# Reordering of the late rank, slot, local-column and edge-weight steps on the Vector and Tensor engines in the edge-sort phase

A Trainium2 kernel in raw Bass, reviewed for correctness before it was run.

## The reference

~~~python
import numpy as np
import jax
import jax.numpy as jnp
def _softmax(x, axis=-1):
    return jax.nn.softmax(x, axis=axis)
def _gelu(x):
    return jax.nn.gelu(x, approximate=True)
def _silu(x):
    return jax.nn.silu(x)
def _sigmoid(x):
    return jax.nn.sigmoid(x)
def _layernorm(x, axis=-1, eps=1e-05):
    m = jnp.mean(x, axis=axis, keepdims=True)
    v = jnp.var(x, axis=axis, keepdims=True)
    return (x - m) / jnp.sqrt(v + eps)
def _scatter_add(tgt, idx, src, axis=0):
    return tgt.at[idx].add(src)
def _segment_sum(src, seg, n):
    return jax.ops.segment_sum(src, seg, n)
kernel_name = 'mk_gps_d1_gnn_r32_65b0d6'
def setup_inputs(seed: int=0):
    np.random.seed(seed)
    _w = jnp.asarray
    def _rec_inputs():
        import jax
        import jax.numpy as jnp
        _gk = jax.random.key(seed)
        x = -0.0002117 + 1 * jax.random.normal(jax.random.fold_in(_gk, 1), (3125, 256), jnp.float32)
        _s = jax.random.randint(jax.random.fold_in(_gk, 2), (25000,), 0, 3125, jnp.int32)
        _d = jax.random.randint(jax.random.fold_in(_gk, 3), (25000,), 0, 3125, jnp.int32)
        _loop = jnp.arange(3125, dtype=jnp.int32)
        src = jnp.concatenate([_s, _d, _loop])
        dst = jnp.concatenate([_d, _s, _loop])
        _o = jnp.argsort(dst, stable=True)
        src = src[_o]
        dst = dst[_o]
        edge_weight = jax.random.uniform(jax.random.fold_in(_gk, 12), (53125,), jnp.float32, 0.0, 1)
        return (x, src, dst, edge_weight)
    x, src, dst, edge_weight = _rec_inputs()
    def _L0_gnn_setup():
        import jax, jax.numpy as jnp
        import numpy as np
        N_NODES = 3125
        N_EDGES = 100000
        D_IN = 256
        D_OUT = 256
        key = jax.random.key(seed)
        k1, k2, k3, k4, k5 = jax.random.split(key, 5)
        X = jax.random.normal(k1, (N_NODES, D_IN), dtype=jnp.float32)
        edge_row = jax.random.randint(k2, (N_EDGES,), 0, N_NODES, dtype=jnp.int32)
        edge_col = jax.random.randint(k3, (N_EDGES,), 0, N_NODES, dtype=jnp.int32)
        edge_val = jax.random.uniform(k4, (N_EDGES,), dtype=jnp.float32)
        W = jax.random.normal(k5, (D_OUT, D_IN), dtype=jnp.float32) * (6.0 / (D_IN + D_OUT)) ** 0.5
        b = jnp.zeros((D_OUT,), dtype=jnp.float32)
        return {'X': X, 'edge_row': edge_row, 'edge_col': edge_col, 'edge_val': edge_val, 'W': W, 'b': b}
    _L0_gnn_all = _L0_gnn_setup()
    _L0_gnn_in = {k: v for k, v in _L0_gnn_all.items() if k in ('W', 'b')}
    del _L0_gnn_all
    def _L0_mix_setup():
        import jax, jax.numpy as jnp
        import numpy as np
        N, F, C, H = (32, 128, 256, 8)
        D = C // H
        EPS_ATTN = 1e-06
        EPS_LN = 1e-05
        def layer_norm(x, g, b):
            mu = jnp.mean(x, axis=-1, keepdims=True)
            var = jnp.var(x, axis=-1, keepdims=True)
            return (x - mu) * jax.lax.rsqrt(var + EPS_LN) * g + b
        key = jax.random.key(seed)
        ks = jax.random.split(key, 8)
        s = 1.0 / np.sqrt(C)
        return {'x': jax.random.normal(ks[0], (N, F, C), jnp.float32), 'Wqkv': jax.random.uniform(ks[1], (3 * C, C), jnp.float32, -s, s), 'ln1_g': jnp.ones((C,), jnp.float32), 'ln1_b': jnp.zeros((C,), jnp.float32), 'W1': jax.random.uniform(ks[2], (C, C), jnp.float32, -s, s), 'b1': jax.random.uniform(ks[3], (C,), jnp.float32, -s, s), 'W2': jax.random.uniform(ks[4], (C, C), jnp.float32, -s, s), 'b2': jax.random.uniform(ks[5], (C,), jnp.float32, -s, s), 'ln2_g': jnp.ones((C,), jnp.float32), 'ln2_b': jnp.zeros((C,), jnp.float32)}
    _L0_mix_all = _L0_mix_setup()
    _L0_mix_in = {k: v for k, v in _L0_mix_all.items() if k in ('Wqkv', 'ln1_g', 'ln1_b', 'W1', 'b1', 'W2', 'b2', 'ln2_g', 'ln2_b')}
    del _L0_mix_all
    def _L0_ffn_setup():
        import math
        import jax, jax.numpy as jnp
        import numpy as np
        CAPACITY_FACTOR = 1.25
        TOP_K = 2
        LN_EPS = 1e-05
        def _layer_norm(x, gamma, beta):
            mu = jnp.mean(x, axis=-1, keepdims=True)
            var = jnp.var(x, axis=-1, keepdims=True)
            return (x - mu) * jax.lax.rsqrt(var + LN_EPS) * gamma + beta
        key = jax.random.key(seed)
        ks = jax.random.split(key, 4)
        B, S, D, F, E = (8, 128, 256, 512, 8)
        x = jax.random.normal(ks[0], (B, S, D), dtype=jnp.float32)
        Wr = jax.random.normal(ks[1], (D, E), dtype=jnp.float32) / np.sqrt(D)
        br = jnp.zeros((E,), jnp.float32)
        W1 = jax.random.normal(ks[2], (E, D, F), dtype=jnp.float32) / np.sqrt(D)
        b1 = jnp.zeros((E, F), jnp.float32)
        W2 = jax.random.normal(ks[3], (E, F, D), dtype=jnp.float32) / np.sqrt(F)
        b2 = jnp.zeros((E, D), jnp.float32)
        gamma = jnp.ones((D,), jnp.float32)
        beta = jnp.zeros((D,), jnp.float32)
        return {'x': x, 'Wr': Wr, 'br': br, 'W1': W1, 'b1': b1, 'W2': W2, 'b2': b2, 'gamma': gamma, 'beta': beta}
    _L0_ffn_all = _L0_ffn_setup()
    _L0_ffn_in = {k: v for k, v in _L0_ffn_all.items() if k in ('Wr', 'br', 'W1', 'b1', 'W2', 'b2', 'gamma', 'beta')}
    del _L0_ffn_all
    return {'x': x, 'src': src, 'dst': dst, 'edge_weight': edge_weight, 'L0_gnn_W': _L0_gnn_in['W'], 'L0_gnn_b': _L0_gnn_in['b'], 'L0_mix_Wqkv': _L0_mix_in['Wqkv'], 'L0_mix_ln1_g': _L0_mix_in['ln1_g'], 'L0_mix_ln1_b': _L0_mix_in['ln1_b'], 'L0_mix_W1': _L0_mix_in['W1'], 'L0_mix_b1': _L0_mix_in['b1'], 'L0_mix_W2': _L0_mix_in['W2'], 'L0_mix_b2': _L0_mix_in['b2'], 'L0_mix_ln2_g': _L0_mix_in['ln2_g'], 'L0_mix_ln2_b': _L0_mix_in['ln2_b'], 'L0_ffn_Wr': _L0_ffn_in['Wr'], 'L0_ffn_br': _L0_ffn_in['br'], 'L0_ffn_W1': _L0_ffn_in['W1'], 'L0_ffn_b1': _L0_ffn_in['b1'], 'L0_ffn_W2': _L0_ffn_in['W2'], 'L0_ffn_b2': _L0_ffn_in['b2'], 'L0_ffn_gamma': _L0_ffn_in['gamma'], 'L0_ffn_beta': _L0_ffn_in['beta']}
def reference(x, src, dst, edge_weight, L0_gnn_W, L0_gnn_b, L0_mix_Wqkv, L0_mix_ln1_g, L0_mix_ln1_b, L0_mix_W1, L0_mix_b1, L0_mix_W2, L0_mix_b2, L0_mix_ln2_g, L0_mix_ln2_b, L0_ffn_Wr, L0_ffn_br, L0_ffn_W1, L0_ffn_b1, L0_ffn_W2, L0_ffn_b2, L0_ffn_gamma, L0_ffn_beta):
    import jax
    import jax.numpy as jnp
    def _L0_gnn_ref(X, edge_row, edge_col, edge_val, W, b):
        import jax, jax.numpy as jnp
        import numpy as np
        N_NODES = 3125
        N_EDGES = 100000
        D_IN = 256
        D_OUT = 256
        msgs = edge_val[:, None] * X[edge_col]
        h = jax.ops.segment_sum(msgs, edge_row, num_segments=N_NODES)
        return h @ W.T + b
    def _L0_mix_ref(x, Wqkv, ln1_g, ln1_b, W1, b1, W2, b2, ln2_g, ln2_b):
        import jax, jax.numpy as jnp
        import numpy as np
        N, F, C, H = (32, 128, 256, 8)
        D = C // H
        EPS_ATTN = 1e-06
        EPS_LN = 1e-05
        def layer_norm(x, g, b):
            mu = jnp.mean(x, axis=-1, keepdims=True)
            var = jnp.var(x, axis=-1, keepdims=True)
            return (x - mu) * jax.lax.rsqrt(var + EPS_LN) * g + b
        n, f, c = x.shape
        qkv = jnp.einsum('nfc,oc->nfo', x, Wqkv)
        q, k, v = jnp.split(qkv, 3, axis=-1)
        q = q.reshape(n, f, H, D)
        k = k.reshape(n, f, H, D)
        v = v.reshape(n, f, H, D)
        q = jax.nn.elu(q) + 1.0
        k = jax.nn.elu(k) + 1.0
        kv = jnp.einsum('nshd,nshm->nhmd', k, v)
        ksum = jnp.sum(k, axis=1)
        z = 1.0 / (jnp.einsum('nlhd,nhd->nlh', q, ksum) + EPS_ATTN)
        t = jnp.einsum('nlhd,nhmd,nlh->nlhm', q, kv, z)
        t = t.reshape(n, f, c)
        x1 = layer_norm(t + x, ln1_g, ln1_b)
        h = jax.nn.gelu(jnp.einsum('nfc,oc->nfo', x1, W1) + b1, approximate=False)
        y = jnp.einsum('nfc,oc->nfo', h, W2) + b2
        return layer_norm(y + x1, ln2_g, ln2_b)
    def _L0_ffn_ref(x, Wr, br, W1, b1, W2, b2, gamma, beta):
        import math
        import jax, jax.numpy as jnp
        import numpy as np
        CAPACITY_FACTOR = 1.25
        TOP_K = 2
        LN_EPS = 1e-05
        def _layer_norm(x, gamma, beta):
            mu = jnp.mean(x, axis=-1, keepdims=True)
            var = jnp.var(x, axis=-1, keepdims=True)
            return (x - mu) * jax.lax.rsqrt(var + LN_EPS) * gamma + beta
        B, S, D = x.shape
        E = Wr.shape[1]
        N = B * S
        K = TOP_K
        logits = jnp.mean(x, axis=1) @ Wr + br
        routing_weights = jax.nn.softmax(logits, axis=-1)
        capacity = float(math.ceil(N * CAPACITY_FACTOR / E))
        expected_loads = routing_weights.sum(axis=0) * (N / B)
        scale = jnp.where(expected_loads > capacity, capacity / expected_loads, 1.0)
        routing_weights = jax.nn.softmax(routing_weights * scale, axis=-1)
        rw_tok = jnp.broadcast_to(routing_weights[:, None, :], (B, S, E)).reshape(N, E)
        top_w, top_i = jax.lax.top_k(rw_tok, K)
        top_w = jax.nn.softmax(top_w, axis=-1)
        xf = x.reshape(N, D)
        h = jax.nn.gelu(jnp.einsum('nd,edf->enf', xf, W1) + b1[:, None, :], approximate=False)
        y = jnp.einsum('enf,efd->end', h, W2) + b2[:, None, :]
        w_dense = jnp.zeros((N, E), x.dtype).at[jnp.arange(N)[:, None], top_i].add(top_w)
        out = jnp.einsum('ne,end->nd', w_dense, y).reshape(B, S, D)
        out = _layer_norm(out + x, gamma, beta)
        return out
    xn = _layernorm(x, axis=-1)
    x = x + _L0_gnn_ref(xn, src, dst, edge_weight, L0_gnn_W, L0_gnn_b) + _L0_mix_ref(xn[None], L0_mix_Wqkv, L0_mix_ln1_g, L0_mix_ln1_b, L0_mix_W1, L0_mix_b1, L0_mix_W2, L0_mix_b2, L0_mix_ln2_g, L0_mix_ln2_b)[0]
    x = x + _L0_ffn_ref(_layernorm(x, axis=-1)[None], L0_ffn_Wr, L0_ffn_br, L0_ffn_W1, L0_ffn_b1, L0_ffn_W2, L0_ffn_b2, L0_ffn_gamma, L0_ffn_beta)[0]
    return x
_drawn_inputs = setup_inputs
def setup_inputs(seed=0):
    import zlib
    import numpy as np
    out = dict(_drawn_inputs(seed))
    spreads = {'L0_gnn_b': (0.0, 0.362),
     'L0_mix_ln1_g': (1.0, 0.2),
     'L0_mix_ln1_b': (0.0, 0.374),
     'L0_mix_ln2_g': (1.0, 0.2),
     'L0_mix_ln2_b': (0.0, 0.389),
     'L0_ffn_br': (0.0, 0.1),
     'L0_ffn_b1': (0.0, 0.8),
     'L0_ffn_b2': (0.0, 0.702),
     'L0_ffn_gamma': (1.0, 0.2),
     'L0_ffn_beta': (0.0, 0.446)}
    factors = {'L0_mix_Wqkv': 8.0, 'L0_mix_b1': 24.791, 'L0_mix_b2': 7.294, 'L0_ffn_Wr': 8.0}
    for name, (base, spread) in spreads.items():
        noise = np.random.default_rng([zlib.crc32(name.encode()), seed]).standard_normal(out[name].shape)
        drawn = base * np.exp(spread * noise) if base else spread * noise
        out[name] = jnp.asarray(drawn.astype(out[name].dtype))
    for name, factor in factors.items():
        out[name] = (out[name] * factor).astype(out[name].dtype)
    return out
~~~

## The kernel before

This version passed the check below.

Parts that the change does not touch are left out, as marked.

~~~python
import concourse.bass as bass
from concourse import mybir
from contextlib import ExitStack, contextmanager
def gps_layer_program(nc, x, row, col, weight, gnn_wT, gnn_b, qkv_wT, ln1_g, ln1_b, mix_w1T, mix_b1,
                      mix_w2T, mix_b2, ln2_g, ln2_b, router_w, router_b, exp_w1, exp_b1, exp_w2, exp_b2,
                      ffn_g, ffn_b, out, xg_dram):
    f32, bf16, i32, u32 = mybir.dt.float32, mybir.dt.bfloat16, mybir.dt.int32, mybir.dt.uint32
    f32r = mybir.dt.float32r
    ALU, ACT, AX = mybir.AluOpType, mybir.ActivationFunctionType, mybir.AxisListType
    P = 128
    N, C = out.shape
    TILES = x.shape[0] // P
    PAIRS = TILES // 2
    LAST = N - (TILES - 1) * P
    H, HD = 8, C // 8
    HH = H // 2
    CC = C // P
    EPS_ATTN, EPS_LN = 1e-6, 1e-5
    NE, FF = exp_w1.shape[0], exp_w1.shape[2]
    FJ = FF // P
    TOPK = 2
    CAPACITY = float(-(-N * 5 // (4 * NE)))
    EK = row.shape[1]
    GC = 13
    NG = EK // GC
    LC = 64
    assert NG * GC == EK and NG % 4 == 0 and TILES + GC + (TILES * (P - 1)) // P <= LC
    GS = 4
    SETS = NG // GS
    CH = GS * GC
    QS4, CQ = SETS // 2, 2 * CH
    assert CQ <= P and CH <= P // 2 and QS4 * TILES <= 512 and 2 * SETS * TILES + 2 * TILES <= 512 and NG // 2 * TILES <= 512
    HAND = 6
    HANDS = 3
    RC = HANDS * HAND
    ROUNDS = 2 * PAIRS
    GA = NG // QS4
    COLS_A = GA * GC + TILES - 1
    COLS = COLS_A + (NG - GA) * GC + TILES - 1
    BIDS = -(-COLS // RC)
    HANDS_A = COLS_A // HAND
    PER = HAND // 2
    PAIRS_A = HANDS_A * PER
    LATER = NG - GA
    assert GA == 8 and GA == 2 * GS and COLS_A % 2 == 0 and COLS % 2 == 0 and COLS <= 512
    VE = P + HH
    NH = TOPK * FJ
    BLK = 2 * P
    UPS = 4
    NBLK = N // BLK
    EARLY = PAIRS // 2
    assert NBLK == PAIRS and NBLK % 2 == 0 and NH == 8
    ctx = ExitStack()
    with ctx:
        def sb(name, shape, dt=f32):
            return scope.enter_context(nc.sbuf_tensor(name, shape, dt))
        def sem(name):
            return ctx.enter_context(nc.semaphore(name))
        scope = ctx
        X = sb("X", [P, TILES * C])
        XN = sb("XN", [P, TILES * C])
        XS = sb("XS", [P, 2, C])
        ST = sb("ST", [P, TILES * 6])
        MV = sb("MV", [P, TILES, 2])
        SD = sb("SD", [P, TILES])
        RS = sb("RS", [P, TILES])
        NM = sb("NM", [P, TILES])
        ROWC = sb("ROWC", [P, 5, C])
# ... lines 69 to 80 left out
        RW = sb("RW", [P, CC, NE])
        RB = sb("RB", [1, NE])
# ... lines 83 to 85 left out
        XT = sb("XT", [P, CC, 2, P])
        XGS = sb("XGS", [P, 2, 2, C])
        QKVW = sb("QKVW", [P, CC, 3 * C])
        GW = sb("GW", [P, CC, C])
        L1G = sb("L1G", [P, CC])
        L1B = sb("L1B", [P, CC])
        GNB = sb("GNB", [P, C])
# ... lines 93 to 97 left out
        BID = sb("BID", [1, BIDS, -(-RC // 4) * 4], i32)
        VX = sb("VX", [P, 2, CC, VE])
        ARENA = sb("ARENA", [P, 8464])
# ... lines 101 to 110 left out
        EBIGF, EE_AT, LB, DCB = arena(0, EK), EK, arena(2016, NG, TILES), arena(2816, NG, TILES)
        EE = arena(EE_AT, 2 * SETS, GS, TILES)
        OIB, ASB, LHB = arena(0, 2, GC, P), arena(3328, 2, GC, P), arena(6656, 2, GC, LC)
        RING, SEL = arena(0, RC, C), arena(4608, 2 * HAND, P)
        SW, SLO = arena(6144, COLS), arena(6144 + COLS, COLS)
        SPI, SLI, SIX = (arena(6144 + k * COLS, COLS).bitcast(i32) for k in (2, 3, 4))
        assert EE_AT + 2 * NG * TILES <= 2016 and 6144 + 5 * COLS <= 8464 and RC * C <= 4608
        scope = ctx.enter_context(ExitStack())
        EROW = sb("EROW", [P, EK], i32)
        ECOL = sb("ECOL", [P, EK], i32)
        EW = sb("EW", [P, EK])
        EBI = sb("EBI", [P, EK], i32)
        EBF = sb("EBF", [P, EK], bf16)
        LANE = sb("LANE", [P, EK])
        LCOL = sb("LCOL", [P, EK])
        EPC = sb("EPC", [P, EK])
        ECOLF, EROWF = LCOL, LANE
        SLOT = sb("SLOT", [P, EK])
        SLOTI = EBI
        TMPI = sb("TMPI", [P, EK], i32)
        JMAP = sb("JMAP", [P, NG])
        JPAIR = sb("JPAIR", [P, NG // 2])
        OH = sb("OH", [P, TILES, EK], bf16)
        MT = sb("MT", [P, SETS, TILES, GC], bf16)
        SELJ = sb("SELJ", [P, GS, P], bf16)
        PRD = sb("PRD", [P, 2, TILES, GC])
        LHA = sb("LHA", [P, 2, GC, LC])
        OIA = sb("OIA", [P, 2, GC, P])
        GSW = sb("GSW", [P, 2, P])
        GSP = sb("GSP", [P, 2, P])
        OJ = sb("OJ", [P, 2, COLS])
        sort_scope = scope
        scope = ctx.enter_context(ExitStack())
        CNT = sb("CNT", [P, QS4, TILES], bf16)
        TRI = sb("TRI", [P, 6, P], bf16)
        PLACE = sb("PLACE", [P, GS, GC])
        MKF = sb("MKF", [P, GC])
        MK = sb("MK", [P, GC], bf16)
# ... lines 149 to 152 left out
        TCH = sb("TCH", [P, SETS, TILES])
        LINC = sb("LINC", [P, SETS, TILES])
        LOFF = sb("LOFF", [P, SETS, TILES])
        LREL = sb("LREL", [P, SETS, TILES])
        S0 = sb("S0", [P, SETS, TILES])
        S0I = sb("S0I", [P, SETS, TILES], i32)
        TP = sb("TP", [P, SETS, TILES], bf16)
        DC = sb("DC", [P, SETS, TILES])
        DD = sb("DD", [P, SETS, TILES])
        NBI = sb("NBI", [P, 2, TILES], i32)
        NBF = sb("NBF", [P, 2, TILES])
        CBI = sb("CBI", [P, 2, TILES])
        CB = sb("CB", [P, 2, TILES])
        CBD = sb("CBD", [P, 2, TILES])
        CBP = sb("CBP", [P, 2])
        CMP = sb("CMP", [P, COLS])
        scope.close()
        scope = sort_scope
        ASA = sb("ASA", [P, 2, GC, P])
        LD = sb("LD", [P, GC, P])
# ... lines 173 to 176 left out
        QT = sb("QT", [P, CC, TILES * P])
        NK = sb("NK", [P, 2, C])
        EXK = sb("EXK", [P, 2, C])
        KS = sb("KS", [P, 2, C])
        NQ = sb("NQ", [P, CC, 2 * P])
        QR = sb("QR", [P, CC, 2 * P])
        KR = sb("KR", [P, 2, C])
        EQ = sb("EQ", [P, CC, 2 * P])
        KVM = sb("KVM", [P, CC, VE])
        DEN = sb("DEN", [P, 2, H])
        RZ = sb("RZ", [P, 2, H])
        TX = sb("TX", [P, 2, C])
        TN = sb("TN", [P, 2, C])
# ... lines 190 to 194 left out
        HS = sb("HS", [P, CC, 2, P])
# ... lines 196 to 200 left out
        QH = sb("QH", [P, CC, TILES * P], f32r)
        QL = sb("QL", [P, CC, TILES * P], f32r)
        MEANR = sb("MEANR", [1, C])
        NMS = sb("NMS", [P, 1])
        MEAN = sb("MEAN", [P, CC])
        R = sb("R", [1, 12, NE])
        RI = sb("RI", [1, NE], u32)
        WB = sb("WB", [P, TOPK])
# ... lines 209 to 213 left out
        HF = sb("HF", [P, UPS, BLK])
        Y = sb("Y", [P, 2, C])
        YN = sb("YN", [P, 2, C])
        YO = sb("YO", [P, 2, C])
# ... lines 218 to 227 left out
        HFH = [HFH0, sb("HFH1", [P, NH, BLK], f32r)]
        HFL = [HFL0, sb("HFL1", [P, NH, BLK], f32r)]
        bank = [ctx.enter_context(nc.psum_tensor(f"bank{n}", [P, 512], f32)) for n in range(8)]
# ... lines 231 to 278 left out
        placed = [sem(f"placed{j}") for j in range(2)]
        lanes_ready = sem("lanes_ready")
        table_done = sem("table_done")
        slots_ready = sem("slots_ready")
# ... lines 283 to 350 left out
        WEIGHTS_IN = 16 * 12
# ... lines 352 to 356 left out
        X_PARTS = ((0, TILES // 2), (TILES // 2, TILES))
        BATCHES = ((0, 6), (6, 14), (14, 22), (22, TILES))
        AHEAD = 8
        EL_AFTER, LB_AFTER, ED_AFTER, BID_AFTER = 6, 8, 9, 12
        RANKS_PER_TILE = (2, 3)
        EARLY_RANKS = GA // 2
        W_PS = (NG - 4) * GC
        assert P + W_PS <= 512
        A_PAIRS, B_PAIRS = 6, 7
        B_FIRST = PAIRS_A + A_PAIRS * PAIRS
# ... lines 367 to 388 left out
        def upto(n):
            return PAIRS_A * n // LATER
        def span_of(G):
            return (0, COLS_A) if G < GA else (COLS_A, COLS)
# ... lines 393 to 468 left out
        def _(pool):
# ... lines 470 to 529 left out
            def group_columns(G):
# ... lines 531 to 534 left out
                made = pool.tensor_tensor(into[:, :, LC:2 * LC], lh, per_chunk(EPC, G, LC), ALU.mult)
                if G < GA and G % 2:
                    made = pool.tensor_tensor(into[:, :, 0:LC], lh, per_chunk(EW, G, LC), ALU.mult)
                made.then_inc(ap_ready, 1)
            def gather(c):
                r, at = divmod(c, RC)
                k = at % HAND
                if r and k % 2 == 0:
                    pair = (c - RC) // 2
                    pool.wait_ge(chunk_mm[pair % 2], pair // 2 + 1)
# ... lines 545 to 553 left out
            issued = 0
            for n in range(LATER):
                so_far = min(COLS_A, 2 * upto(n + 1) + 8)
                for c in range(issued, so_far):
                    gather(c)
                issued = so_far
                if n + 1 < LATER:
                    group_columns(GA + n + 1)
            for c in range(issued, COLS_A):
# ... lines 563 to 583 left out
        def _(act):
# ... lines 585 to 616 left out
            for t in range(TILES):
                xg_tile(t)
                if t == LB_AFTER:
                    for n in range(2):
                        act.wait_ge(el_done, n + 1)
                        act.copy(LB[:, n * NG // 2:(n + 1) * NG // 2, :],
                                 bank[6 + n][:, 0:NG // 2 * TILES].rearrange("p (g b) -> p g b", b=TILES)).then_inc(lb_ready, 1)
            xg_evacuate(TILES - 2)
            xg_evacuate(TILES - 1)
            chain = Chain(act, act_step)
            act.wait_ge(lanes_ready, 1)
            def lanes(G, last):
                if before(G) >= 0:
# ... lines 630 to 649 left out
            for n in range(LATER):
                G = GA + n
                if G % 4 == 0:
                    act.wait_ge(lanes_ready, G // 4)
                if n >= 2:
                    evacuate(G - 2)
                if G % 4 != 3:
                    lanes(G, last)
                    last = G
            evacuate(NG - 2)
            evacuate(NG - 1)
            for s in range(2):
                act.wait_ge(g_done[s], PAIRS + (s == 0))
# ... lines 663 to 772 left out
            def hidden(b, ns, width=BLK):
                par = b % 2
                for n in ns:
                    s = n % UPS
                    act.wait_ge(up_done, b * NH + (n + 1))
                    if b or n >= UPS:
                        act.wait_ge(hl_ready, b * NH + (n + 1 - UPS))
                    if n == 0 and b >= 2:
                        act.wait_ge(down_done[0], b - 1)
                        act.wait_ge(down_done[1], b - 1)
# ... lines 783 to 790 left out
        def _(dve):
            chain = Chain(dve, dve_step)
            V = nc.vector
# ... lines 794 to 882 left out
            def group_columns():
                half = NG // 2
                for n in range(2):
                    dve.wait_ge(lb_ready, n + 1)
# ... lines 887 to 907 left out
            def slot_rank(g):
# ... lines 909 to 915 left out
                                    OH[:, :, at(s)], ALU.mult).then_inc(rank_read[s], 1)
                for s in range(2):
                    dve.wait_ge(rank_read[s], g + 1)
                    chain.mark(V.tensor_reduce(SLOT[:, at(s)], PRD[:, s, :, :].rearrange("p b k -> p k b"), AX.X, ALU.add))
            def late_rank(q):
                n, G = EARLY_RANKS + q, GA + q
                at = slice(G * GC, (G + 1) * GC)
                chain.settle()
                dve.wait_ge(rank_done[1], n + 1)
                V.tensor_tensor(PRD[:, G % 2, :, :], bank[5][:, 0:TILES * GC].rearrange("p (b k) -> p b k", k=GC),
                                OH[:, :, at], ALU.mult).then_inc(rank_read[1], 1)
                dve.wait_ge(rank_read[1], n + 1)
                chain.mark(V.tensor_reduce(SLOT[:, at], PRD[:, G % 2, :, :].rearrange("p b k -> p k b"), AX.X, ALU.add))
            def slots_of(lo, hi):
                at = slice(lo * GC, hi * GC)
                chain.settle()
                chain.link(V.tensor_copy(SLOTI[:, at], SLOT[:, at]))
                chain.mark(V.tensor_scalar(TMPI[:, at], SLOTI[:, at], 7, None, ALU.arith_shift_right))
                chain.mark(V.tensor_scalar(SLOTI[:, at], SLOTI[:, at], P - 1, None, ALU.bitwise_and))
                chain.settle()
                chain.mark(V.tensor_copy(LCOL[:, at], TMPI[:, at]))
                V.tensor_copy(LANE[:, at], SLOTI[:, at]).then_inc(lanes_ready, 1)
                chain.settle()
            def local_columns(G):
                of = before(G)
                if of >= 0:
                    dve.wait_ge(ap_ready, of + 1)
                    if of % 2 == 0 or of >= GA:
                        dve.wait_ge(as_ready, weighed(of))
                V.tensor_tensor(buffer_of(LHA, LHB, G), per_row(LC), per_chunk(LCOL, G, LC), ALU.is_equal).then_inc(lh_ready, 1)
            def edge_lanes(G):
                if before(G) >= 0:
                    dve.wait_ge(grp_done, before(G) + 1)
                V.tensor_tensor(buffer_of(OIA, OIB, G), per_row(P), per_chunk(LANE, G, P), ALU.is_equal).then_inc(oi_ready[G % 4], 1)
            def edge_weights(G):
                at = G if G < NG - 4 else G - (NG - 4)
                if G == NG - 4:
                    dve.wait_ge(as_ready, weighed(G - 1))
                    chain.link(V.tensor_copy(ew_ps[:, 0:4 * GC], EW[:, W_PS:EK]))
                dve.wait_ge(lh_ready, G + 1)
                if before(G) >= 0:
                    dve.wait_ge(grp_done, before(G) + 1)
                V.tensor_tensor(buffer_of(ASA, ASB, G)[:, :, 0:LC], buffer_of(LHA, LHB, G), per_chunk(ew_ps, at, LC), ALU.mult).then_inc(as_ready, 1)
            def pair_columns(G):
                j, (lo, hi) = G // 2 % 2, span_of(G)
                dve.wait_ge(placed[j], G // 4)
                V.tensor_scalar(OJ[:, j, lo:hi], iota_c[:, lo:hi], JPAIR[:, G // 2:G // 2 + 1], None, ALU.is_equal).then_inc(oj_ready[j], 1)
            def table(n, lo, hi):
                at = slice(lo, hi)
                dve.wait_ge(table_done, n)
                chain.mark(V.tensor_copy(SW[:, at], bank[6][:, at]))
                chain.link(V.tensor_copy(SPI[:, at], bank[7][:, at]))
                chain.mark(V.tensor_scalar(SLI[:, at], SPI[:, at], P - 1, None, ALU.bitwise_and))
                V.tensor_scalar(SIX[:, at], SPI[:, at], 7, None, ALU.arith_shift_right).then_inc(slots_ready, 1)
                chain.settle()
                chain.link(V.tensor_copy(SLO[:, at], SLI[:, at]))
            for g in range(EARLY_RANKS):
                slot_rank(g)
            group_columns()
            column_buckets()
            chain.mark(V.tensor_copy(iota_ps, iota[:, :]))
            chain.mark(V.tensor_copy(ew_ps, EW[:, 0:W_PS]))
            dve.wait_ge(epc_ready, 1)
            slots_of(0, GA)
            dve.wait_ge(lanes_ready, 1)
            for G in range(4):
                local_columns(G)
                edge_lanes(G)
                if G % 2 == 0:
                    edge_weights(G)
            pair_columns(0)
            pair_columns(2)
            for G in range(4, GA):
                local_columns(G)
                if G % 2:
                    edge_lanes(G)
                else:
                    edge_weights(G)
                late_rank(G - 4)
            slots_of(GA, GA + 4)
            dve.wait_ge(lanes_ready, 2)
            pair_columns(4)
            pair_columns(6)
            local_columns(GA)
            edge_weights(GA)
            def targets(r, cols=RC):
                _, base = nc.values_load_multi_w_load_instructions(
                    BID[0:1, bass.ds(r, 1), 0:cols].rearrange("p a c -> p (a c)"), engines=[mybir.EngineType.DVE],
                    min_val=0, max_val=(TILES - 1) * C,
                    skip_runtime_bounds_check_because="BID counts the buckets whose first column is at or before the "
                    "column, less one: the first bucket starts at column 0, so it lies in 0 .. TILES - 1, times C")
                return base
            def select(t, k):
                at = bass.ds(t * HAND + k, 1)
                ins = V.tensor_scalar(SEL[:, t % 2 * HAND + k, :], iota[:, :], SLO[:, at], SW[:, at], ALU.is_equal, ALU.mult)
                if k == HAND - 1 or t * HAND + k == COLS - 1:
                    ins.then_inc(sel_ready, 1)
            def add(base, c):
                pair, half = divmod(c, 2)
                if half == 0:
                    dve.wait_ge(chunk_mm[pair % 2], pair // 2 + 1)
                if c:
                    dve.wait_ge(x_added, c)
                xt = X[:, bass.ds(base[c % RC], C)]
                V.tensor_tensor(xt, pair_bank(pair)[:, half * C:(half + 1) * C], xt, ALU.add).then_inc(x_added, 1)
            base = {}
            def columns(lo, hi):
                for c in range(2 * lo, 2 * hi):
                    t, k = divmod(c, HAND)
                    if c % RC == 0:
                        base[0] = targets(c // RC, min(RC, COLS - c))
                    add(base[0], c)
                    if c + 2 * HAND < (2 * PAIRS_A if hi <= PAIRS_A else COLS):
                        select(t + 2, k)
            def first_hands(t):
                for h in (t, t + 1):
                    for k in range(HAND):
                        select(h, k)
            table(1, 0, COLS_A)
            first_hands(0)
            dve.wait_ge(x_biased, TILES)
            for n in range(LATER):
                G = GA + n
                if n:
                    columns(upto(n - 1), upto(n))
                if n + 4 < LATER:
                    late_rank(n + 4)
                if G % 4 == 3 and G + 1 < NG:
                    slots_of(G + 1, G + 5)
                    dve.wait_ge(lanes_ready, G // 4 + 1)
                if G + 1 < NG:
                    local_columns(G + 1)
                    if (G + 1) % 4 == 3:
                        edge_lanes(G + 1)
                    edge_weights(G + 1)
                if G % 2:
                    pair_columns(G - 1)
            columns(upto(LATER - 1), upto(LATER))
            table(2, COLS_A, COLS)
            first_hands(HANDS_A)
            def a_feature(i, slots):
                m = len(slots)
                dve.wait_ge(ek_ready, i + 1)
                if i:
                    dve.wait_ge(kvacc_done, i)
                V.tensor_tensor(KS[:, 0:m, :], KR[:, 0:m, :], EXK[:, 0:m, :], ALU.add).then_inc(ks_ready, 1)
                n = len(slots) * P
                dve.wait_ge(eq_ready, i + 1)
                V.tensor_tensor(QT[:, :, toks(2 * i, n)], QR[:, :, 0:n], EQ[:, :, 0:n], ALU.add).then_inc(qt_ready, 1)
            for i in range(PAIRS):
                p = a_at(i)
                columns(p, p + 4)
                a_feature(i, (0, 1))
                columns(p + 4, p + A_PAIRS)
            p = b_at(0)
            columns(p, p + 2)
            a_feature(PAIRS, (0,))
            dve.wait_ge(kv_summed, 1)
            for c in range(CC):
                ins = V.tensor_tensor(KVM[:, c, :], bank[4][:, c * VE:(c + 1) * VE], hmask[:, :], ALU.mult)
                ins.then_inc(kvm_ready, 1)
            def links(steps, carried=False):
                for step in steps:
                    for op in step:
                        ins = op()
                    chain.mark(ins)
                    if carried and step is steps[-1]:
                        settle_for_aggr()
                    else:
                        chain.settle()
            def aggregate(m, slots, var):
                for s in slots:
                    ins = V.bn_aggr(MV2[:, m, s, :], ST2[:, m, s, :])
                ins.then_inc(var, 1)
            def b_attend(i, slots):
                per_s = lambda f: [lambda s=s: f(s) for s in slots]
                dve.wait_ge(t_done, i + 1)
                if i:
                    dve.wait_ge(x1_ready, i)
                ps = lambda s: bank[1 + s][:, 0:CC * VE].rearrange("p (c n) -> p c n", n=VE)
                links([
                    per_s(lambda s: V.tensor_scalar(DEN[:, s, :].rearrange("p (c h) -> p c h", c=CC), ps(s)[:, :, P:VE], EPS_ATTN, None, ALU.add)),
                    per_s(lambda s: V.reciprocal(RZ[:, s, :], DEN[:, s, :])),
                    [lambda s=s, c=c: V.tensor_tensor(
                        TX[:, s, c * P:(c + 1) * P].rearrange("p (h d) -> p h d", d=HD),
                        ps(s)[:, c, 0:P].rearrange("p (h d) -> p h d", d=HD),
                        RZ[:, s, c * HH:(c + 1) * HH].rearrange("p (h o) -> p h o", o=1).to_broadcast([P, HH, HD]), ALU.mult)
                        for s in slots for c in range(CC)],
                    per_s(lambda s: V.tensor_tensor(TX[:, s, :], TX[:, s, :], XN[:, tile(2 * i + s)], ALU.add)),
                    per_s(lambda s: V.bn_stats(ST2[:, 0, s, :], TX[:, s, :])),
                ], carried=True)
                aggregate(0, slots, var1)
            def b_x1(i, slots):
                n = len(slots)
                dve.wait_ge(sd1, i + 1)
                chain.link(V.reciprocal(RS2[:, 0, 0:n], SD2[:, 0, 0:n]))
                V.scalar_tensor_tensor(out=NM2[:, 0:n], in0=MV2[:, 0, 0:n, 0], scalar=-1.0, in1=RS2[:, 0, 0:n],
                                       op0=ALU.mult, op1=ALU.mult).then_inc(nm1, 1)
            def b_out(i, slots):
                dve.wait_ge(y_done, i + 1)
                links([[lambda s=s: V.bn_stats(ST2[:, 1, s, :], bank[3 + s][:, 0:C]) for s in slots]], carried=True)
                aggregate(1, slots, var2)
                dve.wait_ge(var2, i + 1)
                for s in slots:
                    ins = V.scalar_tensor_tensor(out=TN[:, s, :], in0=bank[3 + s][:, 0:C], scalar=MV2[:, 1, s, 0:1],
                                                 in1=L2G, op0=ALU.subtract, op1=ALU.mult)
                ins.then_inc(y_used, 1)
            def b_update(i, slots, p):
                n = len(slots)
                dve.wait_ge(sd2, i + 1)
                chain.link(V.reciprocal(RS2[:, 1, 0:n], SD2[:, 1, 0:n]))
                dve.wait_ge(x_added, 2 * p)
                dve.wait_ge(y_used, i + 1)
                for s in slots:
                    xt = X[:, tile(2 * i + s)]
                    ins = V.scalar_tensor_tensor(out=xt, in0=TN[:, s, :], scalar=RS2[:, 1, s:s + 1], in1=xt,
                                                 op0=ALU.mult, op1=ALU.add)
                chain.link(ins)
            columns(p + 2, p + 5)
# ... lines 1135 to 1317 left out
        def _(pe):
            T = nc.tensor
# ... lines 1320 to 1369 left out
            def rank(g):
                pe.wait_ge(m_ready, 2 * g // GS + 1)
                for s in range(2):
                    G = 2 * g + s
# ... lines 1374 to 1378 left out
            def late_rank(q):
                G = GA + q
# ... lines 1381 to 1383 left out
                T.matmul(ps, before_me[:, :], OH[:, :, G * GC:(G + 1) * GC], start=True, stop=False)
                T.matmul(ps, SELJ[:, G % GS, :], MT[:, G // GS, :, :], start=False, stop=True).then_inc(rank_done[1], 1)
            def spread(n, done):
                pe.wait_ge(ee_ready, n + 1)
                for half in range(2):
                    if n:
                        pe.wait_ge(lb_ready, half + 1)
                    T.matmul(bank[6 + half][:, 0:NG // 2 * TILES], ones[0:P // 2, :],
                             EE[0:P // 2, n * SETS + half * SETS // 2:n * SETS + (half + 1) * SETS // 2, :, :].rearrange("p s j b -> p (s j b)"),
                             start=True, stop=True).then_inc(done, 1)
            def bucket_of_columns():
                pe.wait_ge(bid_cmp, 2)
                pe.wait_ge(ed_read, 2)
                T.matmul(bank[6][0:1, 0:COLS], ones[0:TILES, 0:1], CMP[0:TILES, :], start=True, stop=True).then_inc(bid_sum, 1)
            pe.wait_ge(gw_in, 16)
            transpose_xn(0)
            transpose_xn(1)
            ranked = 0
            for t in range(TILES):
                xg_tile(t)
                if t == EL_AFTER:
                    spread(0, el_done)
                if t == ED_AFTER:
                    spread(1, ed_done)
                if t == BID_AFTER:
                    bucket_of_columns()
                while ranked < min(EARLY_RANKS, RANKS_PER_TILE[0] * (t + 1) // RANKS_PER_TILE[1]):
                    rank(ranked)
                    ranked += 1
            pe.wait_ge(bid_ready, 1)
            def group(G):
                of, s = before(G), turn(G)
                if G % 2 == 0 or G >= GA:
                    pe.wait_ge(as_ready, weighed(G))
                pe.wait_ge(ap_ready, G + 1)
                pe.wait_ge(oi_ready[G % 4], G // 4 + 1)
                if of >= 0:
                    pe.wait_ge(gs_ready[of // 2 % 2], moved(of))
                left, right = buffer_of(ASA, ASB, G), buffer_of(OIA, OIB, G)
                for k in range(GC):
                    ins = T.matmul(bank[s][:, 0:P], left[:, k, :], right[:, k, :], start=(k == 0), stop=(k == GC - 1))
                ins.then_inc(grp_done, 1)
            def place(G):
                j, (lo, hi) = G // 2 % 2, span_of(G)
                pe.wait_ge(gs_ready[j], moved(G + 1))
                pe.wait_ge(oj_ready[j], G // 4 + 1)
                T.matmul(bank[6][:, lo:hi], GSW[:, j, :], OJ[:, j, lo:hi], start=False, stop=False, skip_group_check=True)
                T.matmul(bank[7][:, lo:hi], GSP[:, j, :], OJ[:, j, lo:hi], start=False, stop=False, skip_group_check=True).then_inc(placed[j], 1)
            def open_table(lo, hi):
                for n in range(2):
                    T.matmul(bank[6 + n][:, lo:hi], zeros[:, :], iota_c[:, lo:hi], start=True, stop=False)
            def close_table(lo, hi):
                for n in range(2):
                    ins = T.matmul(bank[6 + n][:, lo:hi], zeros[:, :], iota_c[:, lo:hi], start=False, stop=True)
                ins.then_inc(table_done, 1)
            def pairs(lo, hi):
                for pair in range(lo, hi):
                    t, j = divmod(pair, PER)
                    r, h = divmod(t, HANDS)
                    if j == 0:
                        pe.wait_ge(sel_ready, t + 1)
                        pe.wait_ge(gathered[h], 16 * (r * HAND + min(HAND, COLS - t * HAND)))
                    if pair >= 2:
                        pe.wait_ge(x_added, 2 * (pair - 1))
                    for u in range(2):
                        k = 2 * j + u
                        ins = T.matmul(pair_bank(pair)[:, u * C:(u + 1) * C], SEL[:, t % 2 * HAND + k, :], RING[:, h * HAND + k, :],
                                       start=True, stop=True)
                    ins.then_inc(chunk_mm[pair % 2], 1)
            open_table(0, COLS_A)
            for n in range(2):
                pe.wait_ge(xg_evac[n], PAIRS + (n == 0))
            for G in range(GA):
                if G >= 4:
                    late_rank(G - 4)
                group(G)
                if G % 2 and G > 1:
                    place(G - 3)
            place(GA - 2)
            close_table(0, COLS_A)
            late_rank(4)
            pe.wait_ge(slots_ready, 1)
            open_table(COLS_A, COLS)
            for n in range(LATER):
                G = GA + n
                group(G)
                if n and G % 2 == 0:
                    place(G - 2)
                pairs(upto(n), upto(n + 1))
                if n + 5 < LATER:
                    late_rank(n + 5)
            place(NG - 2)
            close_table(COLS_A, COLS)
            pe.wait_ge(w_in, WEIGHTS_IN)
            pe.wait_ge(slots_ready, 2)
            pe.wait_ge(x_added, 2 * PAIRS_A)
            T.matmul(bank[4][:, 0:CC * VE], zeros[:, :], iota_c[:, 0:CC * VE], start=True, stop=False)
            def a_transpose(i, slots):
                if i:
                    pe.wait_ge(a_xt, i)
                for s in slots:
                    ins = transpose_tile(bank[0][:, s * C:(s + 1) * C], XN[:, tile(2 * i + s)])
                ins.then_inc(a_tp, 1)
            def a_project(i, slots):
                pe.wait_ge(a_xt, i + 1)
                if i:
                    pe.wait_ge(ks_ready, i)
                for s in slots:
                    for c in range(CC):
                        ins = T.matmul(bank[2 + s][:, :], XT[:, c, s, :], QKVW[:, c, C:3 * C], start=(c == 0), stop=(c == CC - 1))
                    ins.then_inc(kv_done[s], 1)
                if i:
                    pe.wait_ge(eq_ready, i)
                n = len(slots) * P
                for h in range(CC):
                    for c in range(CC):
                        ins = T.matmul(bank[5][:, h * 2 * P:h * 2 * P + n], QKVW[:, c, h * P:(h + 1) * P],
                                       XT[:, c, 0:len(slots), :], start=(c == 0), stop=(c == CC - 1))
                ins.then_inc(q_done, 1)
            def a_outer(i, slots, rows=P):
                pe.wait_ge(ks_ready, i + 1)
                for s in slots:
                    for c in range(CC):
                        ins = T.matmul(bank[4][:, c * VE:(c + 1) * VE], KS[0:rows, s, c * P:(c + 1) * P], VX[0:rows, s, c, :],
                                       start=False, stop=False, skip_group_check=True)
                ins.then_inc(kvacc_done, 1)
            for i in range(PAIRS):
                p = a_at(i)
                a_transpose(i, (0, 1))
                pairs(p, p + 2)
                a_project(i, (0, 1))
                pairs(p + 2, p + A_PAIRS)
                a_outer(i, (0, 1))
            p = b_at(0)
            a_transpose(PAIRS, (0,))
            pairs(p, p + 2)
            a_project(PAIRS, (0,))
            pairs(p + 2, p + 3)
            a_outer(PAIRS, (0,), LAST)
            T.matmul(bank[4][:, 0:CC * VE], zeros[:, :], iota_c[:, 0:CC * VE], start=False, stop=True).then_inc(kv_summed, 1)
            pairs(p + 3, p + 5)
            pe.wait_ge(kvm_ready, CC)
            pe.wait_ge(qt_ready, PAIRS + 1)
            def b_attend(i, slots):
                if i:
                    pe.wait_ge(var1, i)
                for s in slots:
                    for c in range(CC):
                        ins = T.matmul(bank[1 + s][:, c * VE:(c + 1) * VE], QT[:, c, toks(2 * i + s)], KVM[:, c, :], start=True, stop=True)
                ins.then_inc(t_done, 1)
            def b_transpose(i, slots):
                if i:
                    pe.wait_ge(x1t, i)
                pe.wait_ge(x1_ready, i + 1)
                for s in slots:
                    ins = transpose_tile(bank[0][:, s * C:(s + 1) * C], XS[:, s, :])
                ins.then_inc(x1tp, 1)
            def b_hidden(i, slots):
                n = len(slots) * P
                pe.wait_ge(x1t, i + 1)
                if i:
                    pe.wait_ge(hs_ready, i)
                for h in range(CC):
                    for c in range(CC):
                        ins = T.matmul(bank[5][:, h * 2 * P:h * 2 * P + n], W1[:, c, h * P:(h + 1) * P],
                                       XT[:, c, 0:len(slots), :], start=(c == 0), stop=(c == CC - 1))
                ins.then_inc(h_done, 1)
            def b_project(i, slots):
                pe.wait_ge(hs_ready, i + 1)
                if i:
                    pe.wait_ge(y_used, i)
                for s in slots:
# ... lines 1556 to 1669 left out
def kernel(**inputs):
# ... lines 1671 to 1702 left out
    for name, a in laid.items():
        a = _np.ascontiguousarray(a)
        arrays[f"in_{name}"] = a
        args.append(nc.dram_tensor(f"in_{name}", a.shape, _mybir.dt.from_np(a.dtype), kind="ExternalInput").ap())
    f32 = _mybir.dt.float32
    args.append(nc.dram_tensor("out_0", (n, c), f32, kind="ExternalOutput").ap())
    args.append(nc.dram_tensor("xg_rows", (tiles * 128, c), f32, kind="Internal").ap())
# ... lines 1710 to 1713 left out
~~~

## The change

The change moves the Vector engine's preparation of the next edge group ahead of its column additions, so that the Tensor engine finds the local columns and weights of group G + 1 ready sooner. Late ranks run one step further ahead on both engines: the Vector engine takes rank 4 before the loop and rank n + 5 in trip n. The Tensor engine issues rank 5 before the loop and rank n + 6 in trip n. With ranks finished earlier, `slots_of` can run at `G % 4 == 2`, two groups before its lanes are needed, and the direct wait on `lanes_ready` in the loop is dropped.

~~~diff
--- before.py
+++ after.py
@@ -993,8 +993,9 @@
                     edge_weights(G)
                 late_rank(G - 4)
             slots_of(GA, GA + 4)
             dve.wait_ge(lanes_ready, 2)
+            late_rank(4)
             pair_columns(4)
             pair_columns(6)
             local_columns(GA)
             edge_weights(GA)
@@ -1035,22 +1036,21 @@
             first_hands(0)
             dve.wait_ge(x_biased, TILES)
             for n in range(LATER):
                 G = GA + n
+                if G + 1 < NG:
+                    local_columns(G + 1)
+                    edge_weights(G + 1)
                 if n:
                     columns(upto(n - 1), upto(n))
-                if n + 4 < LATER:
-                    late_rank(n + 4)
-                if G % 4 == 3 and G + 1 < NG:
-                    slots_of(G + 1, G + 5)
-                    dve.wait_ge(lanes_ready, G // 4 + 1)
-                if G + 1 < NG:
-                    local_columns(G + 1)
-                    if (G + 1) % 4 == 3:
-                        edge_lanes(G + 1)
-                    edge_weights(G + 1)
+                if G % 2 == 0 and G + 1 < NG and (G + 1) % 4 == 3:
+                    edge_lanes(G + 1)
                 if G % 2:
                     pair_columns(G - 1)
+                if n + 5 < LATER:
+                    late_rank(n + 5)
+                if G % 4 == 2 and G + 2 < NG:
+                    slots_of(G + 2, G + 6)
             columns(upto(LATER - 1), upto(LATER))
             table(2, COLS_A, COLS)
             first_hands(HANDS_A)
             def a_feature(i, slots):
@@ -1461,18 +1461,19 @@
                     place(G - 3)
             place(GA - 2)
             close_table(0, COLS_A)
             late_rank(4)
+            late_rank(5)
             pe.wait_ge(slots_ready, 1)
             open_table(COLS_A, COLS)
             for n in range(LATER):
                 G = GA + n
                 group(G)
                 if n and G % 2 == 0:
                     place(G - 2)
                 pairs(upto(n), upto(n + 1))
-                if n + 5 < LATER:
-                    late_rank(n + 5)
+                if n + 6 < LATER:
+                    late_rank(n + 6)
             place(NG - 2)
             close_table(COLS_A, COLS)
             pe.wait_ge(w_in, WEIGHTS_IN)
             pe.wait_ge(slots_ready, 2)
~~~

## The check

The check is the build for the chip, then a run in the instruction-level simulator with its race detector on. The run must end, and the outputs must be finite and agree with the reference within bounds. The ways it can end:

A. it passes
B. a data race: two accesses to the same memory (SBUF, PSUM or DRAM) that nothing orders, a PSUM bank conflict among them
C. a semaphore race: a wait that different increments can meet, or an increment or clear that is not ordered with a wait and can change what the wait sees
D. deadlock or hang: instructions wait on each other for ever, whether the build finds the cycle, the simulator stops, or the run times out
E. NaN or inf turns up in an output or on the way
F. wrong values: finite, but they differ from the reference by more than the check allows
G. a read of memory that was never written or still holds another tile's data, or an access out of bounds
H. the build refuses the kernel: no space, an operand or instruction that the hardware rules do not allow, or a check of the builder such as low-precision accumulation
I. the chip stops the program with an error

## The review, before the run

The sizes come first. TILES = 25, EK = 416, GC = 13, NG = 32, GA = 8, LATER = 24, EARLY_RANKS = 4, COLS_A = 128, COLS = 464 and PAIRS_A = 63.

**Rank coverage.** The Vector engine now runs `late_rank` for q = 0..3, then 4, then n + 5 for n = 0..18. That is 0..23, each once and in order. The Tensor engine runs 0..3, 4, 5, then n + 6 for n = 0..17, which is also 0..23 in order. The total counts on `rank_done[1]` and `rank_read[1]` match.

**slots_of.** At G = 10 it needs groups 12..15, so q = 4..7, and q = 7 is taken just before it in the same trip. The last call is at G = 26 for 28..31, where q = 23 has just been taken. `lanes_ready` reaches 7, and ACT's `G // 4` wait at G = 28 asks for 7.

**LANE without the direct wait.** `edge_lanes(15)` reads LANE written by `slots_of(12, 16)`, and the Vector engine no longer waits on `lanes_ready` itself. It does wait on `grp_done` for `before(15)`. With two A buffers in the later phase that should be group 13. Group 13 needs ACT's lanes, and ACT issues those after `act.wait_ge(lanes_ready, 3)`, so the write is ordered transitively. `before` is not shown, so this is slightly less sure. LCOL is covered by the closing `chain.settle()`.

**Loop lag.** The Tensor engine's `pairs(upto(n), upto(n + 1))` can need `x_added` from Vector trip n + 1. Ahead of those additions that trip now has `local_columns(G + 2)` and `edge_weights(G + 2)`. These need group G done, and the Tensor engine issues group G before those pairs. Vector `late_rank(n + 5)` needs the Tensor rank issued at the end of trip n − 1, and the columns that release that trip's pairs precede it. No cycle appears inside the loop.

**Entry to the loop.** This place deserves the least trust. The Vector order is now `slots_of(GA, GA + 4)`, `dve.wait_ge(lanes_ready, 2)`, `late_rank(4)`, `pair_columns(4)`, `pair_columns(6)`.

- Vector `late_rank(4)` has n = 8 and executes `dve.wait_ge(rank_done[1], n + 1)`, a wait for 9.
- The four early ranks give 4 (their increments are not shown, but the n + 1 numbering fixes them), and Tensor `late_rank(0..3)` gives 8. The ninth increment comes only from Tensor `late_rank(4)`.
- The Tensor engine issues `late_rank(4)` after the loop over G < GA, after `place(GA - 2)` and after `close_table(0, COLS_A)`.
- In that loop, G = 7 runs `place(G - 3)`, which is `place(4)`. It executes `pe.wait_ge(oj_ready[j], G // 4 + 1)` with j = 0 and value 2.
- `oj_ready[0]` has 1 from `pair_columns(0)`. The second increment is from `pair_columns(4)`, which now stands behind the blocked `late_rank(4)` on the Vector queue.
- `place(6)` likewise needs `oj_ready[1]` at 2, from `pair_columns(6)`.

The Vector engine therefore waits for rank 4, and the Tensor engine cannot reach rank 4 until the Vector engine makes the pair columns. Both queues are in program order for these waits. Every even G has its `pair_columns` on the Vector engine, so no other source for the missing increment is visible. In the previous version the pair columns came first and rank 4 was taken inside the loop, so the cycle did not exist.

Tensor `late_rank(5)` before `slots_ready` would be harmless had Vector rank 4 been placed after both pair columns.

**Races before that point.** Nothing earlier in program order changed, so a race report ahead of the stall is unlikely. No shape, dtype, allocation or arithmetic changed.

Chances: A 2%, B 2%, C 1%, D 93%, E 0.3%, F 0.7%, G 0.5%, H 0.3%, I 0.2%.

Forecast: D

## The result

The version deadlocked.

~~~text
DeadlockException: Deadlock detected!
simulate(): machine quiescent with 17 timeline(s) still parked — deadlock:
  core 0 I-10870: parked on DeviceAcquire { device: Engine { engine: PE, component: WAIT_STAGE }, role: OTHER, parts: DeviceParts { mask: 65535, mode: 0 } }
  core 0 I-10870: parked on SemWait { wait: SyncWait { sync_type: semaphore, id: 159, ant_name: Some("oj_ready0"), wait_mode: sem_ge_imm, wait_value: Some(2), wait_reg: None }, receive_overhead_ns: 29 }
  core 0 I-10871: parked on DeviceAcquire { device: Engine { engine: PE, component: WAIT_STAGE }, role: OTHER, parts: DeviceParts { mask: 65535, mode: 0 } }
  core 0 I-10873: parked on DeviceAcquire { device: Engine { engine: PE, component: WAIT_STAGE }, role: OTHER, parts: DeviceParts { mask: 65535, mode: 0 } }
  core 0 I-108: parked on SemWait { wait: SyncWait { sync_type: semaphore, id: 165, ant_name: Some("slots_ready"), wait_mode: sem_ge_imm, wait_value: Some(2), wait_reg: None }, receive_overhead_ns: 0 }
  core 0 I-2450: parked on SemWait { wait: SyncWait { sync_type: semaphore, id: 156, ant_name: Some("grp_done"), wait_mode: sem_ge_imm, wait_value: Some(9), wait_reg: None }, receive_overhead_ns: 4 }
  core 0 I-338: parked on SemWait { wait: SyncWait { sync_type: semaphore, id: 149, ant_name: Some("lh_ready"), wait_mode: sem_ge_imm, wait_value: Some(9), wait_reg: None }, receive_overhead_ns: 8 }
  core 0 I-4095: parked on SemWait { wait: SyncWait { sync_type: semaphore, id: 143, ant_name: Some("rank_done1"), wait_mode: sem_ge_imm, wait_value: Some(9), wait_reg: None }, receive_overhead_ns: 7 }
  core 0 I-4097: parked on DeviceAcquire { device: Engine { engine: DVE, component: WAIT_STAGE }, role: OTHER, parts: DeviceParts { mask: 65535, mode: 0 } }
  core 0 I-4099: parked on DeviceAcquire { device: Engine { engine: DVE, component: WAIT_STAGE }, role: OTHER, parts: DeviceParts { mask: 65535, mode: 0 } }
  core 0 I-4101: parked on DeviceAcquire { device: Engine { engine: DVE, component: WAIT_STAGE }, role: OTHER, parts: DeviceParts { mask: 65535, mode: 0 } }
  core 0 I-4103: parked on DeviceAcquire { device: Engine { engine: DVE, component: WAIT_STAGE }, role: OTHER, parts: DeviceParts { mask: 65535, mode: 0 } }
  Core 0: DVE waits for PE, PE waits for DVE.
  The program has branches, so an instruction said to be still to come may never run.
  Core 0: DVE is stuck at I-4095 (TensorTensor, kernel.py:925): rank_done1 (Sem143) is 8 and must be >= 9. PE I-10881 (Matmult, kernel.py:1385) would add 1, but comes 9 instructions after I-10870, where PE is stuck; 19 more instructions would add to it.
[cut]
~~~

## The repair

A later version passed the same check. Against the failing version:

~~~diff
--- before.py
+++ after.py
@@ -988,19 +988,18 @@
             for G in range(4, GA):
                 local_columns(G)
                 if G % 2:
                     edge_lanes(G)
                 else:
                     edge_weights(G)
                 late_rank(G - 4)
             slots_of(GA, GA + 4)
             dve.wait_ge(lanes_ready, 2)
-            late_rank(4)
             pair_columns(4)
             pair_columns(6)
             local_columns(GA)
             edge_weights(GA)
             def targets(r, cols=RC):
                 _, base = nc.values_load_multi_w_load_instructions(
                     BID[0:1, bass.ds(r, 1), 0:cols].rearrange("p a c -> p (a c)"), engines=[mybir.EngineType.DVE],
                     min_val=0, max_val=(TILES - 1) * C,
                     skip_runtime_bounds_check_because="BID counts the buckets whose first column is at or before the "
@@ -1028,34 +1027,36 @@
                     add(base[0], c)
                     if c + 2 * HAND < (2 * PAIRS_A if hi <= PAIRS_A else COLS):
                         select(t + 2, k)
             def first_hands(t):
                 for h in (t, t + 1):
                     for k in range(HAND):
                         select(h, k)
             table(1, 0, COLS_A)
             first_hands(0)
+            late_rank(4)
             dve.wait_ge(x_biased, TILES)
             for n in range(LATER):
                 G = GA + n
                 if G + 1 < NG:
                     local_columns(G + 1)
                     edge_weights(G + 1)
                 if n:
                     columns(upto(n - 1), upto(n))
                 if G % 2 == 0 and G + 1 < NG and (G + 1) % 4 == 3:
                     edge_lanes(G + 1)
                 if G % 2:
                     pair_columns(G - 1)
                 if n + 5 < LATER:
                     late_rank(n + 5)
                 if G % 4 == 2 and G + 2 < NG:
                     slots_of(G + 2, G + 6)
+                    dve.wait_ge(lanes_ready, (n + 2) // 4 + 2)
             columns(upto(LATER - 1), upto(LATER))
             table(2, COLS_A, COLS)
             first_hands(HANDS_A)
             def a_feature(i, slots):
                 m = len(slots)
                 dve.wait_ge(ek_ready, i + 1)
                 if i:
                     dve.wait_ge(kvacc_done, i)
                 V.tensor_tensor(KS[:, 0:m, :], KR[:, 0:m, :], EXK[:, 0:m, :], ALU.add).then_inc(ks_ready, 1)
@@ -1456,20 +1457,20 @@
             for G in range(GA):
                 if G >= 4:
                     late_rank(G - 4)
                 group(G)
                 if G % 2 and G > 1:
                     place(G - 3)
             place(GA - 2)
             close_table(0, COLS_A)
             late_rank(4)
+            pe.wait_ge(slots_ready, 1)
             late_rank(5)
-            pe.wait_ge(slots_ready, 1)
             open_table(COLS_A, COLS)
             for n in range(LATER):
                 G = GA + n
                 group(G)
                 if n and G % 2 == 0:
                     place(G - 2)
                 pairs(upto(n), upto(n + 1))
                 if n + 6 < LATER:
                     late_rank(n + 6)
~~~

## Which parts matter

Each of these was run through the same check:

- the repair without its part at lines 1053 to 1053 (from `columns(upto(LATER - 1), upto(LATER))`) of the failing version: passed the check
- the repair without its part at lines 1465 to 1466 (from `late_rank(5)`) of the failing version: passed the check
- only the part of the repair at lines 997 to 997 (from `late_rank(4)`) of the failing version: deadlocked, as before
- only the part of the repair at lines 1037 to 1037 (from `dve.wait_ge(x_biased, TILES)`) of the failing version: deadlocked, as before
- only the part of the repair at lines 1053 to 1053 (from `columns(upto(LATER - 1), upto(LATER))`) of the failing version: deadlocked, as before
- only the part of the repair at lines 1465 to 1466 (from `late_rank(5)`) of the failing version: deadlocked, as before

## Why

The fault is the place of one call on the Vector queue. After `slots_of(GA, GA + 4)` and `dve.wait_ge(lanes_ready, 2)` the failing version runs, in this order, `late_rank(4)`, `pair_columns(4)`, `pair_columns(6)`.

On the Tensor queue the matching steps stand the other way round. The loop over `range(GA)` ends at G = 7, which runs `group(7)` and then `place(G - 3)`, that is `place(4)`. After the loop come `place(GA - 2)`, `close_table(0, COLS_A)` and only then `late_rank(4)`.

**Vector side.** In `late_rank(4)`, n = EARLY_RANKS + 4 = 8, so it waits for `rank_done[1]` to reach 9. Four early ranks and Tensor `late_rank(0..3)` give 8. The tool reports exactly that: "rank_done1 (Sem143) is 8 and must be >= 9".

The instruction that would add the ninth comes "9 instructions after I-10870, where PE is stuck". The "19 more instructions" agree with Tensor ranks 5 to 23.

**Tensor side.** `place(4)` has j = 4 // 2 % 2 = 0 and waits for `oj_ready[0]` to reach 4 // 4 + 1 = 2. `pair_columns(0)` gave the first increment. `pair_columns(4)` gives the second, and it stands behind the blocked `late_rank(4)`. The tool shows I-10870 parked on `oj_ready0` with value 2.

So Vector `late_rank(4)` waits for Tensor `late_rank(4)`. That stands behind Tensor `place(4)`, which waits for Vector `pair_columns(4)`, which stands behind Vector `late_rank(4)`. The version before took rank 4 inside the later loop, after the pair columns, so it had no such cycle.

**The repair.** Two of its parts together form the cure: the call is removed before `pair_columns(4)` and put back after `first_hands(0)`. By then the Vector engine has issued both pair columns. It has also passed the `table_done` wait in `table(1, 0, COLS_A)`, which `close_table` meets just before Tensor `late_rank(4)`. The cycle is gone rather than hidden, and the later version passed the whole check.

Neither half is enough. With the second call alone, the early call stays and so does the cycle; that run deadlocked.

With the removal alone, rank 4 is never taken. Vector `late_rank(5)` then cannot finish: it needs `rank_read[1]` at 10, while its own increment would bring it to 9 at most. It may stop sooner, at its wait for `rank_done[1]`, if the lines of Tensor `late_rank` that are left out wait for rank 4 to be read. That run also deadlocked. Its message is not shown, so this second cause is read from the code.

Two other parts can each be left out:
- The added `dve.wait_ge(lanes_ready, (n + 2) // 4 + 2)`: the repair without it passed.
- Moving `pe.wait_ge(slots_ready, 1)` ahead of Tensor `late_rank(5)`: the repair without it passed. With Vector rank 4 behind `table(1, 0, COLS_A)`, the early rank 5 closes no cycle.

Each of these was left out singly. The move of `late_rank(4)` with both left out at once is not run. Whether the call could stand directly after `pair_columns(6)` is also not run.

## On a chip

The same stall should occur on a chip, ending in a timeout, because the cycle lies in the kernel's own semaphore waits and not in a rule of the checker. This rests on the code and on the Trainium skill, "TensorE: Matmul & The Clock Gate", by which VectorE's queue is strict FIFO and matmuls keep program order, so neither engine can run a later Vector instruction or matmul ahead of its blocked one. The page lets the Tensor engine pull weight loads ahead, but the missing `rank_done[1]` increment is on a matmul. Not run on a chip.

## The review in hindsight

The review forecast the right letter and named the exact cycle. The deciding step was to put numbers on both waits at the entry to the loop. Vector `late_rank(4)` needs `rank_done[1]` at 9 with only 8 available, and `place(4)` needs `oj_ready[0]` at 2 with only 1 available. It then checked where the missing increments stand in each queue. The tool printed both wait values, 9 and 2, and the count of 8, as computed; the part of its message shown does not print the count of `oj_ready[0]`.

Two side judgements also held. The review treated the dropped `lanes_ready` wait as ordered through `grp_done`, with some doubt because `before` is left out; the repair passed without that wait restored. It called Tensor `late_rank(5)` ahead of `slots_ready` harmless once Vector rank 4 follows both pair columns, and the repair without that reorder passed, with the rank further back still, after `first_hands(0)`.

The total rank counts, which the review showed to match, could not reveal the fault. Only the relative order of the calls in the two queues did. No real flaw appears.

## What to carry to other kernels

When a consumer step is moved earlier on one engine, write the order of the same steps on the producing engine beside it, and look for a wait placed ahead of the increment that the producer needs to get that far. Matching totals of increments and waits do not exclude a cycle: here all 24 late ranks matched on both engines and the kernel still deadlocked. Give the code before and just inside a pipelined loop its own trace, since the first step taken ahead is moved by hand there. Removing a misplaced step is not the same as moving it: taking `late_rank(4)` out without putting it back also deadlocked.
